# A change to a kernel

A Trainium2 kernel in Tile for eight cores. Each change is traced through the code before it is run; then its result is given, and at the end why.

## The inputs

From the reference program:

~~~python
kernel_name = 'mk_decoder_postln_d1_seqx_r8_bb0b5a'
~~~

The reference program's inputs, by name, type and shape, before any split over the cores:

~~~text
x: bfloat16 [16, 128, 128]
ctx_1024: bfloat16 [16, 128, 128]
L0_attn_Wq: bfloat16 [128, 128]
L0_attn_bq: bfloat16 [128]
L0_attn_Wk: bfloat16 [128, 128]
L0_attn_bk: bfloat16 [128]
L0_attn_Wv: bfloat16 [128, 128]
L0_attn_bv: bfloat16 [128]
L0_attn_Wo: bfloat16 [128, 128]
L0_attn_bo: bfloat16 [128]
L0_attn_Weq: bfloat16 [128, 128]
L0_attn_beq: bfloat16 [128]
L0_attn_Wek: bfloat16 [128, 128]
L0_attn_bek: bfloat16 [128]
L0_attn_amp_w: bfloat16 [16, 128]
L0_attn_amp_b: bfloat16 [16]
L0_attn_ph_w: bfloat16 [16, 128]
L0_attn_ph_b: bfloat16 [16]
L0_attn_mix_w: bfloat16 [16, 8, 8]
L0_attn_mix_b: bfloat16 [16, 8]
L0_attn_ln_g: bfloat16 [128]
L0_attn_ln_b: bfloat16 [128]
L0_xattn_Wq: bfloat16 [128, 128]
L0_xattn_bq: bfloat16 [128]
L0_xattn_Wk: bfloat16 [128, 128]
L0_xattn_bk: bfloat16 [128]
L0_xattn_Wv: bfloat16 [128, 128]
L0_xattn_bv: bfloat16 [128]
L0_xattn_Wo: bfloat16 [128, 128]
L0_xattn_bo: bfloat16 [128]
L0_ffn_gate_w: bfloat16 [16, 128]
L0_ffn_w1: bfloat16 [16, 128, 64]
L0_ffn_w3: bfloat16 [16, 128, 64]
L0_ffn_w2: bfloat16 [16, 64, 128]
~~~

## The kernel

This version passes the check below.

~~~python
from contextlib import ExitStack
import ml_dtypes
import numpy as np
from concourse import mybir
from concourse.libnrt import PhysicalAddress, get_dma_mask_from_physical, logical_to_physical_core_id
BF = mybir.dt.bfloat16
FH = mybir.dt.float16
F32 = mybir.dt.float32
ALU = mybir.AluOpType
AF = mybir.ActivationFunctionType
ET = mybir.EngineType
P = 128
H = 16
HD = 8
ISC = float(1.0 / np.sqrt(8.0))
RT = float(np.sqrt(128.0))
def input_shard_spec():
    s = (("core_a", "core_b", "hbm"), None, None)
    return {"x": s, "ctx_1024": s}
def _tables():
    p = np.arange(P)
    mask4 = ((p[:, None] % 32) // 8 == np.arange(4)[None, :]).astype(np.float32)
    blk = ((p[:, None] // 8) == np.arange(H)[None, :]).astype(np.float32)
    sel = np.zeros((P, 8, P), np.float32)
    for a in range(8):
        for q in range(P):
            sel[2 * a + q // 64, a, q] = 1.0
    pos = 2 * (p % 64) + p // 64
    dec = 0.5 * np.exp(-0.1 * np.abs(pos[:, None] - pos[None, :]).astype(np.float32))
    bf = ml_dtypes.bfloat16
    return np.concatenate([mask4, blk], axis=1).astype(bf), sel.reshape(P, 1024).astype(bf), dec.astype(np.float32)
def _eps_cols():
    e = 128e-5
    a = np.float16(np.sqrt(e))
    if float(a) ** 2 > e:
        a = np.nextafter(a, np.float16(0))
    b = np.float16(np.sqrt(e - float(a) ** 2))
    return float(a), float(b)
def kernel(tc, ins, outs):
    nc = tc.nc
    out = outs[0]
    V, S, G, T = nc.vector, nc.scalar, nc.gpsimd, nc.tensor
    tb_np, sel_np, dec_np = _tables()
    tb_d = nc.inline_tensor(tb_np, name="c_tb")
    sel_d = nc.inline_tensor(sel_np, name="c_sel")
    dec_d = nc.inline_tensor(dec_np, name="c_dec")
    with (
        tc.sbuf_pool(name="const", bufs=1) as cp,
        tc.sbuf_pool(name="work", bufs=1) as wp,
        tc.sbuf_pool(name="exps", bufs=8) as ep,
        tc.psum_pool(name="sc", bufs=4) as scp,
        tc.psum_pool(name="mm", bufs=4) as mp,
        tc.manual_schedule(),
        ExitStack() as stack,
    ):
        def row(ap):
            return ap.rearrange("(o p) -> o p", o=1)
        def col(ap):
            return ap.rearrange("(p o) -> p o", o=1)
        A = lambda k: ins["L0_attn_" + k]
        X = lambda k: ins["L0_xattn_" + k]
        def load(eng, name, shape, src, dt=BF):
            t = cp.tile(shape, dt, name=name)
            eng.dma_start(out=t[:], in_=src)
            return t
        S.preload_act_table_set("silu_and_others")
        br = cp.tile([P, 672], BF, name="br")
        V.memset(br[:], 0.0)
        ones = cp.tile([P, 256], BF, name="ones")
        V.memset(ones[:], 1.0)
        qb = br[:, 0:512].rearrange("p (i q) -> p i q", i=4)
        apb = br[:, 512:544]
        xvrow = br[:, 544:672]
        sp, gp = nc.sync, nc.gpsimd
        x_sb = load(sp, "x_sb", [P, 2, P], ins["x"][:, :, :].rearrange("b t d -> t b d"))
        ident = cp.tile([P, P], BF, name="ident")
        G.memset(ident[:], 1.0)
        G.affine_select(out=ident[:], in_=ident[:], pattern=[[-1, P]], compare_op=ALU.is_equal, fill=0.0, base=0, channel_multiplier=1)
        Wek = load(sp, "Wek", [P, P], A("Wek")[:, :])
        Weq = load(sp, "Weq", [P, P], A("Weq")[:, :])
        gp.dma_start(out=qb[0:1, 1, :], in_=row(A("bek")[:]))
        gp.dma_start(out=qb[0:1, 0, :], in_=row(A("beq")[:]))
        tb = load(gp, "tb", [P, 20], tb_d[:, :])
        gp.dma_start(out=qb[0:1, 2, :], in_=row(A("bq")[:]))
        Wk = load(sp, "Wk", [P, P], A("Wk")[:, :])
        Wq = load(sp, "Wq", [P, P], A("Wq")[:, :])
        apw = cp.tile([32, P], BF, name="apw")
        sp.dma_start(out=apw[0:16, :], in_=A("amp_w")[:, :])
        sp.dma_start(out=apw[16:32, :], in_=A("ph_w")[:, :])
        gp.dma_start(out=apb[0:1, 0:16], in_=row(A("amp_b")[:]))
        gp.dma_start(out=apb[0:1, 16:32], in_=row(A("ph_b")[:]))
        mixn = load(sp, "mixn", [P, HD], A("mix_w").rearrange("h o d -> (h o) d"))
        dec = load(sp, "dec", [P, P], dec_d[:, :], F32)
        Wv = load(sp, "Wv", [P, P], A("Wv")[:, :])
        rv = cp.tile([P, 384], BF, name="rv")
        bd = cp.tile([P, H, HD], BF, name="bd")
        G.tensor_tensor(bd[:], mixn[:].unsqueeze(1).to_broadcast([P, H, HD]), tb[:, 4:20].unsqueeze(2).to_broadcast([P, H, HD]), ALU.mult)
        G.tensor_copy(rv[:, 0:P], ident[:])
        bvc = load(gp, "bvc", [P, 1], col(A("bv")[:]))
        mbc = load(gp, "mbc", [P, 1], A("mix_b")[:, :].rearrange("h (d o) -> (h d) o", o=1))
        Wo = load(sp, "Wo", [P, P], A("Wo")[:, :])
        c_sb = load(sp, "c_sb", [P, 2, P], ins["ctx_1024"][:, :, :].rearrange("b t d -> t b d"))
        xWk = load(sp, "xWk", [P, P], X("Wk")[:, :])
        xWv = load(sp, "xWv", [P, P], X("Wv")[:, :])
        lnb = load(sp, "lnb", [P, P], row(A("ln_b")[:]).to_broadcast([P, P]))
        lng = load(sp, "lng", [P, P], row(A("ln_g")[:]).to_broadcast([P, P]))
        xWq = load(sp, "xWq", [P, P], X("Wq")[:, :])
        xWo = load(sp, "xWo", [P, P], X("Wo")[:, :])
        gw = load(sp, "gw", [16, P], ins["L0_ffn_gate_w"][:, :])
        boc = load(sp, "boc", [P, 1], col(A("bo")[:]))
        sp.dma_start(out=qb[0:1, 3, :], in_=row(X("bq")[:]))
        sp.dma_start(out=xvrow[0:1, :], in_=row(X("bv")[:]))
        xboc = load(sp, "xboc", [P, 1], col(X("bo")[:]))
        w2 = load(sp, "w2", [P, 8, P], ins["L0_ffn_w2"][:, :, :].rearrange("(a e) i o -> (e i) a o", e=2))
        sel = load(sp, "sel", [P, 8, P], sel_d[:, :].rearrange("e (a q) -> e a q", a=8))
        w1 = load(sp, "w1", [P, 16, 64], ins["L0_ffn_w1"][:, :, :].rearrange("e h i -> h e i"))
        w3 = load(sp, "w3", [P, 16, 64], ins["L0_ffn_w3"][:, :, :].rearrange("e h i -> h e i"))
        pid = cp.tile([P, P], BF, name="pid")
        V.tensor_copy(pid[:].rearrange("p (s t) -> p s t", s=2), ident[:].rearrange("p (t s) -> p s t", s=2))
        nhz = cp.tile([P, 2], F32, name="nhz")
        V.memset(nhz[:, 0:1], -0.5)
        V.memset(nhz[:, 1:2], 0.0)
        nhalf = nhz[:, 0:1]
        vaug = wp.tile([P, 2, H, 9], FH, name="vaug")
        V.memset(vaug[:, :, :, 8:9], 1.0)
        v2aug = wp.tile([P, 2, H, 9], FH, name="v2aug")
        V.memset(v2aug[:, :, :, 8:9], 1.0)
        ea, eb = _eps_cols()
        epsc = cp.tile([P, 2], FH, name="epsc")
        V.memset(epsc[:], 0.0)
        V.memset(epsc[0:1, 0:1], ea)
        V.memset(epsc[0:1, 1:2], eb)
        em = [wp.tile([P, P], BF, name=f"em{b}") for b in range(2)]
        for b in range(2):
            V.memset(em[b][:], 0.0)
        every = wp.tile([64, 2, 8, 256], BF, name="every")
        V.memset(every[:, 0], 0.0)
        S.copy(every[:, 1].rearrange("p r f -> p (r f)").bitcast(F32), nhz[0:64, 1:2].to_broadcast([64, 1024]))
        def tps(srcs, name="ps_t", dt=BF, idn=None):
            ps = mp.tile([P, len(srcs), P], dt, name=name, tag="mm")
            for i, s in enumerate(srcs):
                T.transpose(ps[:, i, : s.shape[0]], s, ident[: s.shape[0], : s.shape[0]])
            return ps
        def flat(t):
            return t.rearrange("p a b -> p (a b)")
        identh = cp.tile([P, P], FH, name="identh")
        V.tensor_copy(identh[:], ident[:])
        cen = cp.tile([P, P], BF, name="cen")
        V.tensor_scalar(cen[:], ident[:], -1.0 / P, None, ALU.add)
        cenh = cp.tile([P, P], FH, name="cenh")
        V.tensor_scalar(cenh[:], ident[:], -1.0 / P, None, ALU.add)
        xT = cp.tile([P, 2, P], BF, name="xT")
        xTf = flat(xT[:])
        psx = mp.tile([P, 2, P], F32, name="psx", tag="mm")
        for b in range(2):
            T.matmul(psx[:, b, :], lhsT=x_sb[:, b, :], rhs=pid[:], start=True, stop=True)
        V.tensor_copy(xT[:], psx[:])
        wA = cp.tile([P, 2, P], BF, name="wA")
        ps = tps([Wek[:], Weq[:]])
        S.copy(wA[:], ps[:])
        idc = cp.tile([P, 2, H, HD], BF, name="idc")
        idf = idc[:].rearrange("p a h d -> p (a h d)")
        i8 = ident[:].rearrange("p (h d) -> p h d", d=8)
        V.tensor_copy(idf[:, 0:P], ident[:])
        V.tensor_copy(idc[:, 1, :, 1:8], i8[:, :, 0:7])
        V.tensor_copy(idc[:, 1, :, 0:1], i8[:, :, 7:8])
        maskrep = cp.tile([P, 4, P], FH, name="maskrep")
        V.tensor_copy(maskrep[:], tb[:, 0:4].unsqueeze(2).to_broadcast([P, 4, P]))
        pek = scp.tile([P, 256], F32, name="pek", tag="sc")
        peq = scp.tile([P, 256], F32, name="peq", tag="sc")
        for i, t in ((0, peq), (1, pek)):
            T.matmul(t[:], lhsT=qb[:, i, :], rhs=ones[:], start=True, stop=False, skip_group_check=True)
        for i, t in ((1, peq), (0, pek)):
            T.matmul(t[:], lhsT=wA[:, i, :], rhs=xTf, start=False, stop=True, skip_group_check=True)
        ekT = wp.tile([P, 256], FH, name="ekT")
        eqT = wp.tile([P, 256], FH, name="eqT")
        qT = wp.tile([P, 256], FH, name="qT")
        kT = wp.tile([P, 256], FH, name="kT")
        eqm = [wp.tile([P, 4, P], FH, name=f"eqm{b}") for b in range(2)]
        qm = [wp.tile([P, 4, P], FH, name=f"qm{b}") for b in range(2)]
        q2m = [wp.tile([P, 4, P], FH, name=f"q2m{b}") for b in range(2)]
        def masked(eng, dst, src):
            eng.tensor_tensor(dst[:], src.unsqueeze(1).to_broadcast([P, 4, P]), maskrep[:], ALU.mult)
        S.copy(eqT[:], peq[:])
        wA2 = cp.tile([P, 2, P], BF, name="wA2")
        ps = tps([Wk[:], Wq[:]])
        S.copy(wA2[:], ps[:])
        S.copy(ekT[:], pek[:])
        masked(V, eqm[0], eqT[:, 0:P])
        ps = tps([apw[:]])
        apT = cp.tile([P, 32], BF, name="apT")
        S.copy(apT[:], ps[:, 0, 0:32])
        pq_ = mp.tile([P, 2, 256], F32, name="pq_", tag="mm")
        sct = {}
        ctxt = {}
        def hslice(j):
            return slice(32 * j, 32 * j + 32)
        def E(b, j):
            sc = scp.tile([P, 4, P], F32, name="sc", tag="sc")
            sct[b, j] = sc
            T.matmul(sc[:], lhsT=ekT[hslice(j), b * P : b * P + P], rhs=eqm[b][hslice(j)], start=True, stop=False, skip_group_check=True)
        def M(b, j):
            sc = sct[b, j]
            V.tensor_tensor(sc[:], sc[:], dec[:].unsqueeze(1).to_broadcast([P, 4, P]), ALU.mult)
        exs = {}
        def SM(b, j):
            sc = sct[b, j]
            T.matmul(sc[:], lhsT=kT[hslice(j), b * P : b * P + P], rhs=qm[b][hslice(j)], start=False, stop=True, skip_group_check=True)
        def EX(b, j):
            ex = ep.tile([P, 4, P], BF, name="ex")
            exs[b, j] = ex
            S.activation(ex[:], sct[b, j][:], AF.Exp, scale=ISC)
        def AVn(b):
            ctxt[b] = mp.tile([P, H, 9], F32, name="ctx", tag="mm")
        def AV(b, j, va):
            for h in range(4):
                T.matmul(ctxt[b][:, 4 * j + h, :], lhsT=exs[b, j][:, h, :], rhs=va[:, b, 4 * j + h, :], start=True, stop=True)
        def CS(b):
            for j in range(4):
                sc = scp.tile([P, 4, P], F32, name="sc", tag="sc")
                T.matmul(sc[:], lhsT=k2T[hslice(j), b * P : b * P + P], rhs=q2m[b][hslice(j)], start=True, stop=True, skip_group_check=True)
                sct[b, j] = sc
        def CX(b, j):
            ex = ep.tile([P, 4, P], BF, name="ex")
            exs[b, j] = ex
            S.activation(ex[:], sct[b, j][:], AF.Exp, scale=ISC)
        rall = wp.tile([P, 4, H], F32, name="rall")
        t12 = wp.tile([P, 2, 2, H, HD], F32, name="t12")
        D = {}
        def n1(b, slot, name):
            ctx = ctxt[b]
            r = rall[:, slot, :]
            V.reciprocal(r, ctx[:, :, 8:9].rearrange("p h o -> p (h o)"))
            cn = wp.tile([P, H, HD], FH, name="cn_" + name)
            V.tensor_tensor(cn[:], ctx[:, :, 0:8], r.unsqueeze(2).to_broadcast([P, H, HD]), ALU.mult)
            D["cn", name] = cn
        def nT(name):
            pt = mp.tile([P, P], FH, name="pt", tag="mm")
            T.transpose(pt[:], D["cn", name][:].rearrange("p h d -> p (h d)"), identh[:])
            D["pt", name] = pt
        def n2(name, eng=None):
            ct = wp.tile([P, P], FH, name="ct_" + name)
            (S.copy if eng is S else V.tensor_copy)(ct[:], D["pt", name][:])
            D["ct", name] = ct
        def opre(name, res_l, res_r, bc):
            po = mp.tile([P, 130], F32, name="po", tag="mm")
            T.matmul(po[:, 128:130], lhsT=ones[:, 0:P], rhs=epsc[:], start=True, stop=True, skip_group_check=True)
            T.matmul(po[:, 0:P], lhsT=res_l, rhs=res_r, start=True, stop=False, skip_group_check=True)
            T.matmul(po[:, 0:P], lhsT=bc[:].to_broadcast([P, P]), rhs=cen[:], start=False, stop=False, skip_group_check=True)
            D["po", name] = po
        def opr(name, wo):
            T.matmul(D["po", name][:, 0:P], lhsT=D["ct", name][:], rhs=wo, start=False, stop=True, skip_group_check=True)
        def rstd(name):
            po = D["po", name]
            junk = wp.tile([P, 130], BF, name="jk_" + name)
            ss = wp.tile([P, 1], F32, name="ss_" + name)
            S.activation(junk[:], po[:], AF.Square, accum_out=ss[:])
            rs = wp.tile([P, 1], F32, name="rs_" + name)
            G.tensor_tensor(rs[:], ss[:], nhalf, ALU.pow)
            D["rs", name] = rs
        x1T = wp.tile([P, 2, P], FH, name="x1T")
        x2T = wp.tile([P, 2, P], FH, name="x2T")
        res = wp.tile([P, 2, P], BF, name="res")
        def z1(b):
            z = wp.tile([P, P], F32, name=f"z{b}")
            V.tensor_tensor(z[:], D["po", f"s{b}"][:, 0:P], lngs[:], ALU.mult)
            D["z", b] = z
        def z2(b):
            z = D["z", b]
            V.scalar_tensor_tensor(z[:], z[:], D["rs", f"s{b}"][:], xb[:, b, :], ALU.mult, ALU.add)
        def z3(b):
            st = wp.tile([P, 6], F32, name=f"st{b}")
            V.bn_stats(st[:], D["z", b][:])
            D["st", b] = st
        def z4(b):
            mv = wp.tile([P, 2], F32, name=f"mv{b}")
            V.bn_aggr(mv[:], D["st", b][:])
            D["mv", b] = mv
        def z5(b):
            ve = wp.tile([P, 1], F32, name=f"ve{b}")
            V.tensor_scalar(ve[:], D["mv", b][:, 1:2], 1e-5, None, ALU.add)
            r2 = wp.tile([P, 1], F32, name=f"r2{b}")
            G.tensor_tensor(r2[:], ve[:], nhalf, ALU.pow)
            D["r2", b] = r2
        def x1n(b):
            x1 = wp.tile([P, P], FH, name=f"x1{b}")
            V.tensor_scalar(x1[:], D["z", b][:], D["mv", b][:, 0:1], D["r2", b][:], ALU.subtract, ALU.mult)
            pt = mp.tile([P, P], FH, name="pt", tag="mm")
            T.transpose(pt[:], x1[:], identh[:])
            D["pt", f"x1{b}"] = pt
        def x1t(b):
            V.tensor_copy(x1T[:, b, :], D["pt", f"x1{b}"][:])
            pq2 = mp.tile([P, P], F32, name="pq2", tag="mm")
            T.matmul(pq2[:], lhsT=qb[:, 3, :], rhs=ones[:, 0:P], start=True, stop=False)
            T.matmul(pq2[:], lhsT=xWqT[:], rhs=x1T[:, b, :], start=False, stop=True)
            D["pq2", b] = pq2
        def q2(b):
            masked(V, q2m[b], D["pq2", b][:])
        def x2n(b):
            x2 = wp.tile([P, P], FH, name=f"x2{b}")
            V.tensor_scalar(x2[:], D["po", f"c{b}"][:, 0:P], D["rs", f"c{b}"][:], RT, ALU.mult, ALU.mult)
            pt = mp.tile([P, P], FH, name="pt", tag="mm")
            T.transpose(pt[:], x2[:], identh[:])
            D["pt", f"x2{b}"] = pt
        def x2t(b):
            V.tensor_copy(x2T[:, b, :], D["pt", f"x2{b}"][:])
        def g1(b):
            pl = mp.tile([P, 16], F32, name="pl", tag="mm")
            T.matmul(pl[:], lhsT=x2T[:, b, :], rhs=gwT[:], start=True, stop=True)
            m8 = wp.tile([P, 8], F32, name=f"m8{b}")
            V.max(m8[:], pl[:])
            t = wp.tile([P, 16], F32, name=f"t{b}")
            S.activation(t[:], pl[:], AF.Tanh, scale=-1.0, bias=m8[:, 0:1])
            D["g", b] = (pl, m8, t)
        def g2(b):
            pl, m8, t = D["g", b]
            dn = wp.tile([P, 16], F32, name=f"dn{b}")
            V.tensor_scalar(dn[:], t[:], 1.0, None, ALU.add)
            V.reciprocal(dn[:], dn[:])
            V.scalar_tensor_tensor(dn[:], t[:], 1.0, dn[:], ALU.subtract, ALU.mult)
            ev = wp.tile([P, 16], F32, name=f"ev{b}")
            sm = wp.tile([P, 1], F32, name=f"sm{b}")
            V.scalar_tensor_tensor(ev[:], pl[:], m8[:, 3:4], dn[:], ALU.is_ge, ALU.mult, accum_out=sm[:])
            V.reciprocal(sm[:], sm[:])
            V.tensor_scalar(em[b][:, 0:16], ev[:], sm[:], None, ALU.mult)
        def g3(b):
            pt = mp.tile([P, P], BF, name="pt", tag="mm")
            T.transpose(pt[:], em[b][:], ident[:])
            scT = wp.tile([P, P], BF, name=f"scT{b}")
            V.tensor_copy(scT[:], pt[:])
            D["scT", b] = scT
        def gu(b, c):
            for n, w in (("g", w1), ("u", w3)):
                t = scp.tile([P, 4, P], F32, name=n, tag="sc")
                D[n, b, c] = t
                for k in range(4):
                    a = 4 * c + k
                    T.matmul(t[:, k, :], lhsT=w[:, 2 * a : 2 * a + 2, :].rearrange("p e i -> p (e i)"), rhs=x2T[:, b, :], start=True, stop=True)
        def silu(b, c):
            sg = wp.tile([P, 4, P], BF, name=f"sg{b}{c}")
            S.activation(sg[:], D["g", b, c][:], AF.Silu)
            D["sg", b, c] = sg
        def uev(b, c):
            ue = wp.tile([P, 4, P], BF, name=f"ue{b}{c}")
            S.copy(ue[:], D["u", b, c][:])
            D["ue", b, c] = ue
        def mulu(b, c):
            sg = D["sg", b, c]
            u = D["ue", b, c] if ("ue", b, c) in D else D["u", b, c]
            V.tensor_tensor(sg[:], sg[:], u[:], ALU.mult)
        def pbm(b, c):
            pb = mp.tile([P, 4, P], F32, name="pb", tag="mm")
            for k in range(4):
                T.matmul(pb[:, k, :], lhsT=sel[:, 4 * c + k, :], rhs=D["scT", b][:], start=True, stop=True)
            D["pb", b, c] = pb
        def actm(b, c):
            act = wp.tile([P, 4, P], BF, name=f"act{b}{c}")
            V.tensor_tensor(act[:], D["sg", b, c][:], D["pb", b, c][:], ALU.mult)
            D["act", b, c] = act
        def fpre(b):
            po = mp.tile([P, 130], F32, name="po", tag="mm")
            T.matmul(po[:, 128:130], lhsT=ones[:, 0:P], rhs=epsc[:], start=True, stop=True, skip_group_check=True)
            T.matmul(po[:, 0:P], lhsT=x2T[:, b, :], rhs=cenh[:], start=True, stop=False, skip_group_check=True)
            D["po", f"f{b}"] = po
        def w2m(b, c):
            po = D["po", f"f{b}"]
            for k in range(4):
                T.matmul(po[:, 0:P], lhsT=D["act", b, c][:, k, :], rhs=w2c[:, 4 * c + k, :], start=False, stop=c == 1 and k == 3, skip_group_check=True)
        def fin(b):
            V.tensor_scalar(res[:, b, :], D["po", f"f{b}"][:, 0:P], D["rs", f"f{b}"][:], RT, ALU.mult, ALU.mult)
        def send(b):
            recv = cc.sems[b]
            for arm in tc.SwitchCoreId([ET.Pool], n=128):
                rank = arm.logical % 8
                base = arm.logical - rank
                phys = [logical_to_physical_core_id(base + r, arm.node_id_4, trn_type="TRN2") for r in range(8)]
                masks = [get_dma_mask_from_physical(p, phys[0]) for p in phys]
                pa = PhysicalAddress.from_phys(phys[0])
                for i in range(2):
                    cc.remote_dma(every[:, b, rank, i * P : i * P + P], res[64 * i : 64 * i + 64, b, :], remote_sem=recv,
                                  pid=pa.pnc, routing_id=pa.rid, dma_engine_mask=masks[rank])
                if rank == 0:
                    cc.wait_inc(recv, 2 * sum(bin(m).count("1") for m in masks), acquire=[every[:]])
            ov = out[:, :, :].rearrange("(r b) (p s) d -> b p r (s d)", b=2, s=2)
            st = (nc.scalar if b else nc.sync).dma_start(out=ov[b], in_=every[:, b])
            if b == 1:
                tc.declare_no_dep(st.ins, D["store"], reason="the two stores write disjoint rows of out")
            D["store"] = st.ins
        cc = stack.enter_context(tc.collective(replica_groups=[list(range(8))], shared_outs=[every[:]], sems=2))
        T.matmul(pq_[:, 1, :], lhsT=wA2[:, 0, :], rhs=xTf, start=True, stop=True, skip_group_check=True)
        T.matmul(pq_[:, 0, :], lhsT=wA2[:, 1, :], rhs=xTf, start=True, stop=False, skip_group_check=True)
        T.matmul(pq_[:, 0, :], lhsT=qb[:, 2, :], rhs=ones[:], start=False, stop=True, skip_group_check=True)
        E(0, 0)
        psm = mp.tile([P, 256], F32, name="psm", tag="mm")
        T.matmul(psm[:], lhsT=bd[:].rearrange("p h d -> p (h d)"), rhs=idf, start=True, stop=True)
        V.tensor_copy(rv[:, P:384], psm[:])
        pap = mp.tile([P, 2, 2, 16], F32, name="pap", tag="mm")
        for b in range(2):
            o = pap[:, b].rearrange("p a h -> p (a h)")
            T.matmul(o, lhsT=xT[:, b, :], rhs=apT[:], start=True, stop=False, skip_group_check=True)
            T.matmul(o, lhsT=ones[:, 0:P], rhs=apb, start=False, stop=True, skip_group_check=True)
        E(0, 1)
        psv = mp.tile([P, 384], F32, name="psv", tag="mm")
        T.matmul(psv[:], lhsT=Wv[:], rhs=rv[:], start=True, stop=True)
        E(0, 2)
        E(0, 3)
        S.copy(kT[:], pq_[:, 1, :])
        S.copy(qT[:], pq_[:, 0, :])
        ta = wp.tile([P, 2, 16], F32, name="ta")
        th = wp.tile([P, 2, 16], F32, name="th")
        s1 = wp.tile([P, 2, 16], F32, name="s1")
        s2 = wp.tile([P, 2, 16], F32, name="s2")
        S.activation(th[:], pap[:, :, 1, :], AF.Tanh)
        S.activation(ta[:], pap[:, :, 0, :], AF.Tanh, scale=0.5)
        S.activation(s1[:], th[:], AF.Sin, scale=3.1415925)
        S.activation(s2[:], th[:], AF.Sin, scale=3.1415925 / 2)
        wV = cp.tile([P, 384], FH, name="wV")
        S.copy(wV[:], psv[:])
        S.preload_act_table_set("exp_and_others")
        masked(G, eqm[1], eqT[:, P:256])
        c12 = wp.tile([P, 2, 2, 16], F32, name="c12")
        aa = wp.tile([P, 2, 16], F32, name="aa")
        G.tensor_scalar(aa[:], ta[:], 1.0, 0.15, ALU.add, ALU.mult)
        G.tensor_tensor(s2[:], s2[:], s2[:], ALU.mult)
        G.tensor_scalar(s2[:], s2[:], -2.0, 1.0, ALU.mult, ALU.add)
        G.tensor_tensor(c12[:, :, 0, :], s2[:], aa[:], ALU.mult)
        G.tensor_tensor(c12[:, :, 1, :], s1[:], aa[:], ALU.mult)
        lngs = cp.tile([P, P], F32, name="lngs")
        G.tensor_scalar(lngs[:], lng[:], RT, None, ALU.mult)
        M(0, 0)
        masked(V, qm[0], qT[:, 0:P])
        pvs = [mp.tile([P, 384], F32, name="pv", tag="mm") for _ in range(2)]
        def pvpre(b):
            pv = pvs[b]
            T.matmul(pv[:], lhsT=bvc[:].to_broadcast([P, P]), rhs=rv[:], start=True, stop=False, skip_group_check=True)
            T.matmul(pv[:, 128:384], lhsT=mbc[:].to_broadcast([P, P]), rhs=idf, start=False, stop=False, skip_group_check=True)
        def pvm(b):
            T.matmul(pvs[b][:], lhsT=xT[:, b, :], rhs=wV[:], start=False, stop=True, skip_group_check=True)
        SM(0, 0)
        M(0, 1)
        EX(0, 0)
        M(0, 2)
        SM(0, 1)
        EX(0, 1)
        pvpre(0)
        pvm(0)
        M(0, 3)
        SM(0, 2)
        E(1, 0)
        masked(V, qm[1], qT[:, P:256])
        EX(0, 2)
        SM(0, 3)
        EX(0, 3)
        def vmix1(b):
            V.tensor_tensor(t12[:, b], pvs[b][:, 128:384].rearrange("p (a h d) -> p (a h) d", a=2, d=8),
                            c12[:, b].rearrange("p a h -> p (a h)").unsqueeze(2).to_broadcast([P, 32, 8]), ALU.mult)
            G.tensor_tensor(t12[:, b, 0], t12[:, b, 0], t12[:, b, 1], ALU.add)
        def vmix3(b):
            V.tensor_tensor(vaug[:, b, :, 0:8], pvs[b][:, 0:128].rearrange("p (h d) -> p h d", d=8), t12[:, b, 0], ALU.add)
        vmix1(0)
        E(1, 1)
        M(1, 0)
        SM(1, 0)
        EX(1, 0)
        vmix3(0)
        M(1, 1)
        E(1, 2)
        SM(1, 1)
        EX(1, 1)
        wOc = cp.tile([P, P], FH, name="wOc")
        psw = mp.tile([P, P], F32, name="psw", tag="mm")
        T.matmul(psw[:], lhsT=Wo[:], rhs=cen[:], start=True, stop=True)
        AVn(0)
        for j in range(4):
            AV(0, j, vaug)
        E(1, 3)
        M(1, 2)
        n1(0, 0, "s0")
        SM(1, 2)
        EX(1, 2)
        S.copy(wOc[:], psw[:])
        nT("s0")
        M(1, 3)
        SM(1, 3)
        EX(1, 3)
        n2("s0")
        opre("s0", xT[:, 0, :], cen[:], boc)
        opr("s0", wOc[:])
        pvpre(1)
        pvm(1)
        vmix1(1)
        rstd("s0")
        w2t = cp.tile([P, 8, 64], F32, name="w2t")
        w2s = cp.tile([P, 8, 1], F32, name="w2s")
        G.tensor_tensor(w2t[:], w2[:, :, 0:64], w2[:, :, 64:128], ALU.add)
        for n in (32, 16, 8, 4, 2):
            G.tensor_tensor(w2t[:, :, 0:n], w2t[:, :, 0:n], w2t[:, :, n : 2 * n], ALU.add)
        G.tensor_tensor(w2s[:], w2t[:, :, 0:1], w2t[:, :, 1:2], ALU.add)
        G.tensor_scalar(w2s[:], w2s[:], 1.0 / P, None, ALU.mult)
        psb = mp.tile([P, 2, P], F32, name="psb", tag="mm")
        T.matmul(psb[:], lhsT=pid[:], rhs=x_sb[:], start=True, stop=False)
        T.matmul(psb[:], lhsT=ident[:], rhs=lnb[:].unsqueeze(1).to_broadcast([P, 2, P]), start=False, stop=True)
        xb = wp.tile([P, 2, P], F32, name="xb")
        S.copy(xb[:], psb[:])
        z1(0)
        vmix3(1)
        AVn(1)
        for j in range(4):
            AV(1, j, vaug)
        wB = cp.tile([P, 2, P], BF, name="wB")
        ps = tps([xWk[:], xWv[:]])
        S.copy(wB[:], ps[:])
        cT = cp.tile([P, 2, P], BF, name="cT")
        ps = tps([c_sb[:, 0, :], c_sb[:, 1, :]])
        S.copy(cT[:], ps[:])
        z2(0)
        n1(1, 1, "s1")
        z3(0)
        nT("s1")
        z4(0)
        z5(0)
        n2("s1")
        opre("s1", xT[:, 1, :], cen[:], boc)
        opr("s1", wOc[:])
        rstd("s1")
        psw = tps([xWq[:]])
        xWqT = cp.tile([P, P], BF, name="xWqT")
        S.copy(xWqT[:], psw[:, 0, :])
        x1n(0)
        z1(1)
        x1t(0)
        z2(1)
        z3(1)
        q2(0)
        z4(1)
        z5(1)
        pk2 = mp.tile([P, 256], F32, name="pk2", tag="mm")
        T.matmul(pk2[:], lhsT=wB[:, 0, :], rhs=flat(cT[:]), start=True, stop=True)
        k2T = wp.tile([P, 256], FH, name="k2T")
        S.copy(k2T[:], pk2[:])
        CS(0)
        pv2 = mp.tile([P, 2, P], F32, name="pv2", tag="mm")
        for b in range(2):
            T.matmul(pv2[:, b, :], lhsT=ones[:, 0:P], rhs=xvrow, start=True, stop=False, skip_group_check=True)
            T.matmul(pv2[:, b, :], lhsT=cT[:, b, :], rhs=wB[:, 1, :], start=False, stop=True, skip_group_check=True)
        x1n(1)
        x1t(1)
        w2c = cp.tile([P, 8, P], FH, name="w2c")
        G.tensor_tensor(w2c[:], w2[:], w2s[:].to_broadcast([P, 8, P]), ALU.subtract)
        for j in range(4):
            CX(0, j)
        V.tensor_copy(v2aug[:, :, :, 0:8], pv2[:].rearrange("p b (h d) -> p b h d", d=8))
        q2(1)
        AVn(0)
        for j in range(4):
            AV(0, j, v2aug)
        CS(1)
        xWoc = cp.tile([P, P], FH, name="xWoc")
        psw = mp.tile([P, P], F32, name="psw", tag="mm")
        T.matmul(psw[:], lhsT=xWo[:], rhs=cen[:], start=True, stop=True)
        S.copy(xWoc[:], psw[:])
        psw = tps([gw[:]])
        gwT = cp.tile([P, 16], BF, name="gwT")
        S.activation(gwT[:], psw[:, 0, 0:16], AF.Copy, scale=0.5)
        n1(0, 2, "c0")
        nT("c0")
        n2("c0")
        opre("c0", x1T[:, 0, :], cenh[:], xboc)
        opr("c0", xWoc[:])
        CX(1, 0)
        CX(1, 1)
        rstd("c0")
        CX(1, 2)
        CX(1, 3)
        S.preload_act_table_set("silu_and_others")
        x2n(0)
        AVn(1)
        for j in range(4):
            AV(1, j, v2aug)
        x2t(0)
        n1(1, 3, "c1")
        g1(0)
        nT("c1")
        gu(0, 0)
        n2("c1")
        opre("c1", x1T[:, 1, :], cenh[:], xboc)
        opr("c1", xWoc[:])
        gu(0, 1)
        silu(0, 0)
        rstd("c1")
        uev(0, 0)
        g2(0)
        g3(0)
        x2n(1)
        x2t(1)
        pbm(0, 0)
        silu(0, 1)
        uev(0, 1)
        g1(1)
        mulu(0, 0)
        gu(1, 0)
        actm(0, 0)
        pbm(0, 1)
        silu(1, 0)
        uev(1, 0)
        gu(1, 1)
        g2(1)
        mulu(0, 1)
        g3(1)
        pbm(1, 0)
        silu(1, 1)
        uev(1, 1)
        actm(0, 1)
        fpre(0)
        w2m(0, 0)
        w2m(0, 1)
        mulu(1, 0)
        actm(1, 0)
        pbm(1, 1)
        rstd("f0")
        mulu(1, 1)
        fpre(1)
        w2m(1, 0)
        actm(1, 1)
        fin(0)
        send(0)
        w2m(1, 1)
        rstd("f1")
        fin(1)
        send(1)
~~~

## The check

Each version is built for the chip and then run in the instruction-level simulator with its race detector on. The run must end, and the outputs must be finite and agree with the reference within bounds. A version can fail by a data race, a semaphore race, a deadlock, NaN or inf, wrong values, a read of memory that it has not written, or a refusal by the build. The simulator fills memory that was never written with NaN and refuses most reads of bytes that still belong to an earlier tile. Tile gives a tile its slot at its first write; tiles of one tag take their slots in the order in which the code first writes them, while other ready work may be reordered; a deadlock over slots is found when the kernel is built.

## Change 1, to the kernel above

~~~diff
--- before.py
+++ after.py
@@ -81,7 +81,6 @@
         gp.dma_start(out=qb[0:1, 1, :], in_=row(A("bek")[:]))
         gp.dma_start(out=qb[0:1, 0, :], in_=row(A("beq")[:]))
         tb = load(gp, "tb", [P, 20], tb_d[:, :])
-        gp.dma_start(out=qb[0:1, 2, :], in_=row(A("bq")[:]))
         Wk = load(sp, "Wk", [P, P], A("Wk")[:, :])
         Wq = load(sp, "Wq", [P, P], A("Wq")[:, :])
         apw = cp.tile([32, P], BF, name="apw")
@@ -89,6 +88,7 @@
         sp.dma_start(out=apw[16:32, :], in_=A("ph_w")[:, :])
         gp.dma_start(out=apb[0:1, 0:16], in_=row(A("amp_b")[:]))
         gp.dma_start(out=apb[0:1, 16:32], in_=row(A("ph_b")[:]))
+        gp.dma_start(out=qb[0:1, 2, :], in_=row(A("bq")[:]))
         mixn = load(sp, "mixn", [P, HD], A("mix_w").rearrange("h o d -> (h o) d"))
         dec = load(sp, "dec", [P, P], dec_d[:, :], F32)
         Wv = load(sp, "Wv", [P, P], A("Wv")[:, :])
@@ -184,8 +184,8 @@
         S.copy(eqT[:], peq[:])
         wA2 = cp.tile([P, 2, P], BF, name="wA2")
         ps = tps([Wk[:], Wq[:]])
+        S.copy(ekT[:], pek[:])
         S.copy(wA2[:], ps[:])
-        S.copy(ekT[:], pek[:])
         masked(V, eqm[0], eqT[:, 0:P])
         ps = tps([apw[:]])
         apT = cp.tile([P, 32], BF, name="apT")
@@ -387,36 +387,37 @@
                 tc.declare_no_dep(st.ins, D["store"], reason="the two stores write disjoint rows of out")
             D["store"] = st.ins
         cc = stack.enter_context(tc.collective(replica_groups=[list(range(8))], shared_outs=[every[:]], sems=2))
-        T.matmul(pq_[:, 1, :], lhsT=wA2[:, 0, :], rhs=xTf, start=True, stop=True, skip_group_check=True)
-        T.matmul(pq_[:, 0, :], lhsT=wA2[:, 1, :], rhs=xTf, start=True, stop=False, skip_group_check=True)
-        T.matmul(pq_[:, 0, :], lhsT=qb[:, 2, :], rhs=ones[:], start=False, stop=True, skip_group_check=True)
-        E(0, 0)
+        pap = mp.tile([P, 2, 2, 16], F32, name="pap", tag="mm")
         psm = mp.tile([P, 256], F32, name="psm", tag="mm")
-        T.matmul(psm[:], lhsT=bd[:].rearrange("p h d -> p (h d)"), rhs=idf, start=True, stop=True)
-        V.tensor_copy(rv[:, P:384], psm[:])
-        pap = mp.tile([P, 2, 2, 16], F32, name="pap", tag="mm")
+        for j in range(4):
+            E(0, j)
         for b in range(2):
             o = pap[:, b].rearrange("p a h -> p (a h)")
             T.matmul(o, lhsT=xT[:, b, :], rhs=apT[:], start=True, stop=False, skip_group_check=True)
             T.matmul(o, lhsT=ones[:, 0:P], rhs=apb, start=False, stop=True, skip_group_check=True)
-        E(0, 1)
-        psv = mp.tile([P, 384], F32, name="psv", tag="mm")
-        T.matmul(psv[:], lhsT=Wv[:], rhs=rv[:], start=True, stop=True)
-        E(0, 2)
-        E(0, 3)
-        S.copy(kT[:], pq_[:, 1, :])
-        S.copy(qT[:], pq_[:, 0, :])
+        T.matmul(psm[:], lhsT=bd[:].rearrange("p h d -> p (h d)"), rhs=idf, start=True, stop=True)
+        T.matmul(pq_[:, 1, :], lhsT=wA2[:, 0, :], rhs=xTf, start=True, stop=True, skip_group_check=True)
+        T.matmul(pq_[:, 0, :], lhsT=wA2[:, 1, :], rhs=xTf, start=True, stop=False, skip_group_check=True)
+        T.matmul(pq_[:, 0, :], lhsT=qb[:, 2, :], rhs=ones[:], start=False, stop=True, skip_group_check=True)
         ta = wp.tile([P, 2, 16], F32, name="ta")
         th = wp.tile([P, 2, 16], F32, name="th")
         s1 = wp.tile([P, 2, 16], F32, name="s1")
         s2 = wp.tile([P, 2, 16], F32, name="s2")
         S.activation(th[:], pap[:, :, 1, :], AF.Tanh)
         S.activation(ta[:], pap[:, :, 0, :], AF.Tanh, scale=0.5)
+        S.copy(rv[:, P:384], psm[:])
+        psv = mp.tile([P, 384], F32, name="psv", tag="mm")
+        T.matmul(psv[:], lhsT=Wv[:], rhs=rv[:], start=True, stop=True)
+        S.copy(kT[:], pq_[:, 1, :])
         S.activation(s1[:], th[:], AF.Sin, scale=3.1415925)
         S.activation(s2[:], th[:], AF.Sin, scale=3.1415925 / 2)
+        S.copy(qT[:], pq_[:, 0, :])
         wV = cp.tile([P, 384], FH, name="wV")
         S.copy(wV[:], psv[:])
         S.preload_act_table_set("exp_and_others")
+        wOc = cp.tile([P, P], FH, name="wOc")
+        psw = mp.tile([P, P], F32, name="psw", tag="mm")
+        T.matmul(psw[:], lhsT=Wo[:], rhs=cen[:], start=True, stop=True)
         masked(G, eqm[1], eqT[:, P:256])
         c12 = wp.tile([P, 2, 2, 16], F32, name="c12")
         aa = wp.tile([P, 2, 16], F32, name="aa")
@@ -436,20 +437,19 @@
             T.matmul(pv[:, 128:384], lhsT=mbc[:].to_broadcast([P, P]), rhs=idf, start=False, stop=False, skip_group_check=True)
         def pvm(b):
             T.matmul(pvs[b][:], lhsT=xT[:, b, :], rhs=wV[:], start=False, stop=True, skip_group_check=True)
+        M(0, 1)
         SM(0, 0)
-        M(0, 1)
+        SM(0, 1)
         EX(0, 0)
         M(0, 2)
-        SM(0, 1)
         EX(0, 1)
         pvpre(0)
         pvm(0)
         M(0, 3)
         SM(0, 2)
-        E(1, 0)
+        SM(0, 3)
         masked(V, qm[1], qT[:, P:256])
         EX(0, 2)
-        SM(0, 3)
         EX(0, 3)
         def vmix1(b):
             V.tensor_tensor(t12[:, b], pvs[b][:, 128:384].rearrange("p (a h d) -> p (a h) d", a=2, d=8),
@@ -458,38 +458,6 @@
         def vmix3(b):
             V.tensor_tensor(vaug[:, b, :, 0:8], pvs[b][:, 0:128].rearrange("p (h d) -> p h d", d=8), t12[:, b, 0], ALU.add)
         vmix1(0)
-        E(1, 1)
-        M(1, 0)
-        SM(1, 0)
-        EX(1, 0)
-        vmix3(0)
-        M(1, 1)
-        E(1, 2)
-        SM(1, 1)
-        EX(1, 1)
-        wOc = cp.tile([P, P], FH, name="wOc")
-        psw = mp.tile([P, P], F32, name="psw", tag="mm")
-        T.matmul(psw[:], lhsT=Wo[:], rhs=cen[:], start=True, stop=True)
-        AVn(0)
-        for j in range(4):
-            AV(0, j, vaug)
-        E(1, 3)
-        M(1, 2)
-        n1(0, 0, "s0")
-        SM(1, 2)
-        EX(1, 2)
-        S.copy(wOc[:], psw[:])
-        nT("s0")
-        M(1, 3)
-        SM(1, 3)
-        EX(1, 3)
-        n2("s0")
-        opre("s0", xT[:, 0, :], cen[:], boc)
-        opr("s0", wOc[:])
-        pvpre(1)
-        pvm(1)
-        vmix1(1)
-        rstd("s0")
         w2t = cp.tile([P, 8, 64], F32, name="w2t")
         w2s = cp.tile([P, 8, 1], F32, name="w2s")
         G.tensor_tensor(w2t[:], w2[:, :, 0:64], w2[:, :, 64:128], ALU.add)
@@ -497,13 +465,43 @@
             G.tensor_tensor(w2t[:, :, 0:n], w2t[:, :, 0:n], w2t[:, :, n : 2 * n], ALU.add)
         G.tensor_tensor(w2s[:], w2t[:, :, 0:1], w2t[:, :, 1:2], ALU.add)
         G.tensor_scalar(w2s[:], w2s[:], 1.0 / P, None, ALU.mult)
+        E(1, 0)
+        E(1, 1)
+        vmix3(0)
+        M(1, 0)
+        M(1, 1)
+        E(1, 2)
+        E(1, 3)
+        pvpre(1)
+        pvm(1)
+        SM(1, 0)
+        SM(1, 1)
+        EX(1, 0)
+        S.copy(wOc[:], psw[:])
+        M(1, 2)
+        EX(1, 1)
+        AVn(0)
+        for j in range(4):
+            AV(0, j, vaug)
+        M(1, 3)
+        vmix1(1)
+        n1(0, 0, "s0")
+        SM(1, 2)
+        SM(1, 3)
+        EX(1, 2)
+        nT("s0")
+        vmix3(1)
+        n2("s0")
+        opre("s0", xT[:, 0, :], cen[:], boc)
+        opr("s0", wOc[:])
+        EX(1, 3)
+        rstd("s0")
         psb = mp.tile([P, 2, P], F32, name="psb", tag="mm")
         T.matmul(psb[:], lhsT=pid[:], rhs=x_sb[:], start=True, stop=False)
         T.matmul(psb[:], lhsT=ident[:], rhs=lnb[:].unsqueeze(1).to_broadcast([P, 2, P]), start=False, stop=True)
         xb = wp.tile([P, 2, P], F32, name="xb")
         S.copy(xb[:], psb[:])
         z1(0)
-        vmix3(1)
         AVn(1)
         for j in range(4):
             AV(1, j, vaug)
~~~

### Trace

1. Hunks in order.
- The `bq` DMA into `qb[0:1, 2, :]` moves behind the two `apb` DMAs, same queue.
- `S.copy(ekT[:], pek[:])` goes ahead of `S.copy(wA2[:], ps[:])`.
- Main block: all four `E(0, j)` first, then `pap`, `psm` and `pq_` matmuls; `psm` is evacuated by ScalarE; `psv` later; `kT`/`qT` copies placed among the activations; `psw`/`wOc` matmul moved up. Tags "mm" and "sc", 4 slots each.
- `M(0, 1)` precedes `SM(0, 0)`; `SM(0, 1)` and `SM(0, 3)` move up; `E(1, 0)` moves down.
- The second-half block is removed.
- It is re-inserted after the `w2t`/`w2s` GpSimd chain, in a new order; `vmix3(1)` comes before `opre("s0")`.

2. Does the later `bq` DMA reach its reader? `V.memset(br[:], 0.0)` precedes it. The reader, `lhsT=qb[:, 2, :]`, is traced far below, so Tile supplies the wait. Row 2 overlaps neither `apb` nor rows 0 and 1.

3. Were all removed pieces put back? `E(1,0..3)`, `M(1,0..3)`, `SM(1,0..3)`, `EX(1,0..3)`, `vmix3(0)`, `psw`, `wOc`, `AVn(0)`, four `AV(0, j)`, `n1`, `nT`, `n2`, `opre`, `opr`, `pvpre(1)`, `pvm(1)`, `vmix1(1)` and `rstd("s0")` each appear once. `vmix3(1)` appears once, ahead of `AV(1, j)`. Name `psw` is not rebound before `S.copy(wOc[:], psw[:])`; the next binding is in the xWq or later part.

4. "sc" slots. First writes: `peq`, `pek`, then `E(0,0)`, `E(0,1)` on the two free slots. `E(0,2)` and `E(0,3)` need `peq` and `pek` released by the `eqT` and `ekT` copies. Could those copies wait on the later matmuls? ScalarE has `eqT`, `ekT`, `wA2`, `apT` in that order, and all their PE inputs precede `E(0,0)`. Closed by that order.
The second round, `E(1, j)`, needs `EX(0, j)` finished. On PE, `SM(0,0)` to `SM(0,3)` all stand before `E(1,0)`; on VectorE, `M(0,0)` to `M(0,3)` stand before `vmix1(0)`. `E(1,0)` can therefore start, and `E(1,3)` follows `EX(0,3)`.

5. "mm" slots by first write: `psx`, ps(Wek), ps(Wk), ps(apw), `pap`, `psm`, `pq_`, `psv`, `psw`, `pv0`, `pv1`, `ctx0`, `pt`, `po`, `psb`, `ctx1`. The `pap = mp.tile` call before `psm` matches this order; `pq_` is declared earlier but only written third.
- `pap` to `psv` take slots freed by the `xT`, `wA`, `wA2` and `apT` copies.
- `psw` needs one of those: `pap` is freed by `ta`'s activation, which depends only on `pap`.
- `pv0` needs `psm`, freed by `S.copy(rv[:, P:384], psm[:])`.
- `pv1` can use `pq_` or `psv`, freed by the `qT` and `wV` copies.
- `ctx0` finds the remaining one of those.
- `pt` needs a further slot: `pv0` is freed by `vmix3(0)`, `psw` by the `wOc` copy. `po` and `psb` follow after `ctx0` (by `n1`), `pv1` (by `vmix3(1)`) and `pt` (by `n2`).
At most four are live.

6. Cross-engine cycle in the early part? ScalarE: `th`, `ta`, `rv`, `kT`, `s1`, `s2`, `qT`, `wV`. PE: `pap`, `psm`, `pq_`, `psv`, `psw`. `psv` waits for `rv`, which waits for `psm`; `wV` waits for `psv`. `psw` waits for `ta`. Every arrow points backward in program order. ScalarE reading PSUM fp32 and writing bf16 SBUF is legal.

7. Cycle in the re-inserted part? VectorE: `vmix1(0)`, `vmix3(0)`, `M(1,0)`, `M(1,1)`, `M(1,2)`, `M(1,3)`, `vmix1(1)`, `n1`, `vmix3(1)`, `n2`. `vmix3(0)` waits for GpSimd's `t12` add, traced before the `w2t` chain. `n1` waits for `AV(0, 3)`, which needs `vaug` from `vmix3(0)` and `EX(0,3)`. `AV(0)` sits on PE ahead of `SM(1,2)`, and `M(1,2)` does not need `AV`. `vmix3(1)` waits for the second GpSimd add, behind the `w2` DMA only. Nothing points forward.

8. Accumulation bits. The Trainium skill's PSUM page says a start clears the whole bank in the quadrants written. Could `pq_[:, 0, :]`'s start break `pq_[:, 1, :]`? That half is one finished matmul; no later accumulation. In `pap`, group b=0 ends before b=1 starts. An `sc` tile is 4·128·4 = 2048 bytes, a bank of its own, and `M`, a VectorE write between `E` and `SM`, leaves its bits set.

9. Row tiles. That page says two TensorE writes from different row tiles into one bank collide. Consecutive `E(0, j)` use rows 32j, but each in its own bank; `SM(0, j)` uses the same rows as its `E`. Reused banks change hands only after an evacuating read, which follows completion.

10. Reads before writes: `qm[0]` follows `qT`; `SM(1, j)` follows `masked(V, qm[1], ...)`; `E(1, 0)` follows `masked(G, eqm[1], ...)`; `opr` follows the `wOc` copy. `ex` has 8 buffers for 8 tiles. ScalarE's copies between Tanh and Sin change no function used; both stay before the exp preload.

11. Weighing: no fault was found. The riskiest access is the early `psw` write, holding an "mm" slot across `pv0` and `pv1`; `S.copy(wOc[:], psw[:])` and `vmix3(0)` release slots before `pt` needs one. The forecast is a pass.

Verdict before the run: it passes the check (chance of passing: 90 in 100).

### Result

The version passed the check.

## Why change 1 passed

A near version read memory that it had not written, or went out of bounds:

~~~text
concourse.bass_interp.WorkerFailure: Worker process crashed during simulation: 1 (exit code 1), 2 (exit code 1), 3 (exit code 1), 4 (exit code 1), 5 (exit code 1), 6 (exit code 1), 7 (exit code 1), 8 (exit code 1)
Worker 1 raised RuntimeError: Attempt to read data for sbuf tensor rv_145 (id: 19) accessed memory that's partially uninitialized
(The other workers' errors are in this exception's `raised`, and on stderr.)
~~~

From that version to this one:

~~~diff
--- before.py
+++ after.py
@@ -400,6 +400,4 @@
         T.matmul(pq_[:, 0, :], lhsT=wA2[:, 1, :], rhs=xTf, start=True, stop=False, skip_group_check=True)
         T.matmul(pq_[:, 0, :], lhsT=qb[:, 2, :], rhs=ones[:], start=False, stop=True, skip_group_check=True)
-        psv = mp.tile([P, 384], F32, name="psv", tag="mm")
-        T.matmul(psv[:], lhsT=Wv[:], rhs=rv[:], start=True, stop=True)
         ta = wp.tile([P, 2, 16], F32, name="ta")
         th = wp.tile([P, 2, 16], F32, name="th")
@@ -409,4 +407,6 @@
         S.activation(ta[:], pap[:, :, 0, :], AF.Tanh, scale=0.5)
         S.copy(rv[:, P:384], psm[:])
+        psv = mp.tile([P, 384], F32, name="psv", tag="mm")
+        T.matmul(psv[:], lhsT=Wv[:], rhs=rv[:], start=True, stop=True)
         S.copy(kT[:], pq_[:, 1, :])
         S.activation(s1[:], th[:], AF.Sin, scale=3.1415925)
~~~

The change most easily breaks at `rv`, the moving operand of the `psv` matmul. The tile `rv` has 384 columns. `G.tensor_copy(rv[:, 0:P], ident[:])` fills only the first 128; the other 256 come from `psm`. The change drops `V.tensor_copy(rv[:, P:384], psm[:])` and writes `S.copy(rv[:, P:384], psm[:])` lower down, among the activations, so the matmul has to move below it. In this version it does: `T.matmul(psv[:], lhsT=Wv[:], rhs=rv[:], start=True, stop=True)` comes directly after the copy, and Tile's tracking of read-after-write makes TensorE wait for ScalarE.

In the near version the same two `psv` lines stood above `ta`, and so above the copy. Tile follows the order in which the code is traced, so a read traced first gets no wait on a write traced later. Its run stopped with `rv_145` "partially uninitialized". The message names the tensor but not the reader; the two hunks move only the `psv` lines, and that matmul reads all of `rv`. The only other reads of `rv`, in `pvpre`, are traced after the copy in both versions, so it is the reader.

The rule, a write traced before its read, comes from the code's order together with the message. On a chip, which was not run, the near version would likely take whatever bytes lay in those columns.

The trace in hindsight. The forecast was right. Step 6 decided it: "`psv` waits for `rv`, which waits for `psm`", with every arrow pointing backward. It asked about a cycle, though, and step 10, on reads before writes, leaves `rv` out; step 11 calls the `psw` slot the riskiest access, which the near run does not support.

Step 10 is false: "`ex` has 8 buffers for 8 tiles". `EX` makes 8 and `CX` another 8, so 16 share 8 slots; the later ones reuse slots after the `AV` reads.

Step 7 is false: "behind the `w2` DMA only". The second `t12` add, itself part of `vmix1(1)`, also follows that call's VectorE multiply and the eight GpSimd instructions of the `w2t`/`w2s` chain.

The pass settles, for the build and the simulator, the slot questions of steps 4 and 5.

To carry over. When a change moves the instruction that fills part of a tile, find every read of the whole tile and check that each is still traced after that write, because Tile makes no wait on a write traced later.
